# A change to a kernel

A Trainium2 kernel in Tile for eight cores. Each change is traced through the code before it is run; then its result is given, and at the end why.

## The inputs

From the reference program:

~~~python
kernel_name = 'mk_prb_d1_jaxref_r8_ba71ea'
~~~

The reference program's inputs, by name, type and shape, before any split over the cores:

~~~text
L0_attn_x: bfloat16 [4, 512, 256]
L0_attn_pre_norm_w: bfloat16 [256]
L0_attn_w_a: bfloat16 [256, 256]
L0_attn_w_i: bfloat16 [256, 256]
L0_attn_w_v: bfloat16 [256, 256]
L0_attn_out_proj_w: bfloat16 [256, 256]
L0_attn_decay_bias: bfloat16 [256]
L0_attn_ffn_norm_w: bfloat16 [256]
L0_attn_w_gate_up: bfloat16 [256, 2048]
L0_attn_w_down: bfloat16 [1024, 256]
L0_ffn_w_router: bfloat16 [256, 8]
L0_ffn_w_fc: bfloat16 [8, 256, 256]
L0_ffn_w_proj: bfloat16 [8, 256, 256]
~~~

## The kernel

This version passes the check below.

~~~python
import concourse.bass as bass
import concourse.tile as tile
from concourse import mybir
BF = mybir.dt.bfloat16
F32 = mybir.dt.float32
ALU = mybir.AluOpType
ACTF = mybir.ActivationFunctionType
ET = mybir.EngineType
def input_shard_spec():
    return {"L0_attn_x": (("core_a", "core_b"), "hbm", None)}
def kernel(tc, ins, outs):
    nc = tc.nc
    out = outs[0]
    x = ins["L0_attn_x"].rearrange("b (t p) c -> p (b t) c", p=128)
    groups = [list(range(8))]
    V, A, G, T = nc.vector, nc.scalar, nc.gpsimd, nc.tensor
    with (
        tc.sbuf_pool(name="w", bufs=1) as wp,
        tc.sbuf_pool(name="s", bufs=1) as sp,
        tc.sbuf_pool(name="r", bufs=8) as rp,
        tc.psum_pool(name="ps", bufs=6) as pp,
        tc.psum_pool(name="acc", bufs=1) as accp,
        tc.manual_schedule(engines={ET.PE, ET.DVE, ET.Activation}),
    ):
        def ps(dt=F32):
            if dt == F32:
                return pp.tile([128, 2, 256], F32, name="ps")
            return pp.tile([128, 4, 256], BF, name="ps")
        def sb(shape, dt, name):
            return sp.tile(shape, dt, name=name)
        x_sb = sb([128, 2, 256], BF, "x_sb")
        nc.sync.dma_start(x_sb[:], x)
        wr = wp.tile([128, 2, 8], BF, name="wr")
        vecs = sb([128, 3, 2], BF, "vecs")
        with nc.allow_non_contiguous_dma("small vectors"):
            nc.scalar.dma_start(vecs[:, 0, :], ins["L0_attn_pre_norm_w"].rearrange("(k p) -> p k", p=128))
            nc.scalar.dma_start(wr[:], ins["L0_ffn_w_router"].rearrange("(k p) e -> p k e", p=128))
            nc.scalar.dma_start(vecs[:, 1, :], ins["L0_attn_decay_bias"].rearrange("(k p) -> p k", p=128))
            nc.scalar.dma_start(vecs[:, 2, :], ins["L0_attn_ffn_norm_w"].rearrange("(k p) -> p k", p=128))
        w_aiv = wp.tile([128, 3, 2, 256], BF, name="w_aiv")
        for j, n in ((1, "L0_attn_w_i"), (0, "L0_attn_w_a"), (2, "L0_attn_w_v")):
            nc.sync.dma_start(w_aiv[:, j, :, :], ins[n].rearrange("(k p) d -> p k d", p=128))
        wfc = [wp.tile([128, 2, 2, 256], BF, name=f"wfc{q}") for q in range(4)]
        wpj = [wp.tile([128, 2, 2, 256], BF, name=f"wpj{q}") for q in range(4)]
        wo = wp.tile([128, 2, 256], BF, name="wo")
        wgu = [wp.tile([128, 2, 2, 512], BF, name=f"wgu{h}") for h in range(2)]
        wd = wp.tile([128, 8, 256], BF, name="wd")
        def ld_fc(q):
            nc.sync.dma_start(wfc[q][:], ins["L0_ffn_w_fc"][2 * q : 2 * q + 2].rearrange("e (k p) d -> p e k d", p=128))
        def ld_pj(q):
            nc.sync.dma_start(wpj[q][:], ins["L0_ffn_w_proj"][2 * q : 2 * q + 2].rearrange("e (k p) d -> p e k d", p=128))
        ld_fc(0); ld_fc(1); ld_fc(2); ld_pj(0)
        nc.sync.dma_start(wo[:], ins["L0_attn_out_proj_w"].rearrange("(k p) d -> p k d", p=128))
        ld_fc(3); ld_pj(1); ld_pj(2); ld_pj(3)
        gu = ins["L0_attn_w_gate_up"].rearrange("(k p) (g h c) -> p k g h c", p=128, g=2, h=2)
        for h in range(2):
            for k in range(2):
                nc.sync.dma_start(wgu[h][:, k], gu[:, k, :, h, :])
        nc.sync.dma_start(wd[:], ins["L0_attn_w_down"].rearrange("(k p) d -> p k d", p=128))
        pid = V.partition_id()
        dm = sb([128, 512], BF, "dm")
        V.memset(dm[:], 0.0)
        tiny = sb([128, 8], F32, "tiny")
        G.memset(tiny[:], 0.5)
        ones = sb([128, 128], BF, "ones")
        G.memset(ones[:], 1.0)
        ident = sb([128, 128], BF, "ident")
        G.affine_select(out=ident[:], in_=ones[:], compare_op=ALU.is_equal, fill=0.0, base=0, pattern=[[-1, 128]], channel_multiplier=1)
        eps6 = sb([128, 1], F32, "eps6")
        G.memset(eps6[:], 1e-6)
        onef = sb([128, 1], F32, "onef")
        G.memset(onef[:], 1.0)
        d1 = sb([128, 512], F32, "d1")
        G.memset(d1[:], 0.0)
        states = sb([128, 16, 2], F32, "states")
        G.memset(states[:], 0.0)
        qx = sb([128, 2, 4], F32, "qx")
        G.memset(qx[:], 1e-10)
        vf = sb([128, 3, 2], F32, "vf")
        G.tensor_copy(vf[:, 0:2], vecs[:, 0:2])
        A.activation(tiny[:, 0:1], tiny[:, 1:2], ACTF.Sqrt)
        def dummy(n):
            p = ps()
            for _ in range(n):
                T.matmul(p[:].rearrange("p m n -> p (m n)"), dm[:, 0:128], dm[:], start=True, stop=True)
        dummy(3)
        mv = sb([128, 2, 2], F32, "mv")
        sts = [sb([128, 6], F32, f"st{t}") for t in range(2)]
        for t in range(2):
            V.bn_stats(sts[t][:], x_sb[:, t, :])
        for t in range(2):
            V.bn_aggr(mv[:, t, :], sts[t][:])
        sd = sb([128, 2, 2], F32, "sd")
        rg = sb([128, 2, 2], F32, "rg")
        V.tensor_scalar(sd[:, 0, :], mv[:, :, 1], 1e-5, None, ALU.add)
        V.tensor_scalar(sd[:, 1, :], mv[:, :, 1], 1.0 + 1e-6, 1e-11, ALU.mult, ALU.add)
        def transposes(src):
            pt = ps(BF)
            for k in range(2):
                for t in range(2):
                    T.transpose(pt[:, k, t * 128 : t * 128 + 128], src[:, t, k * 128 : k * 128 + 128], ident[:])
            return pt
        ptx = transposes(x_sb)
        xT = sb([128, 2, 256], BF, "xT")
        for k in range(2):
            A.copy(xT[:, k, :], ptx[:, k, :])
        A.activation(sd[:], sd[:], ACTF.Sqrt)
        A.activation(tiny[:, 2:3], tiny[:, 1:2], ACTF.Sigmoid)
        V.reciprocal(rg[:], sd[:])
        hb = sb([128, 2, 256], BF, "hb")
        for t in range(2):
            V.tensor_scalar(hb[:, t, :], x_sb[:, t, :], mv[:, t, 0:1], rg[:, 1, t : t + 1], ALU.subtract, ALU.mult)
        xn = sb([128, 2, 256], F32, "xn")
        xs = sb([128, 2, 256], F32, "xs")
        nmr = sb([128, 2], F32, "nmr")
        pl = ps()
        for t in range(2):
            for k in range(2):
                T.matmul(pl[:, t, 0:8], xT[:, k, t * 128 : t * 128 + 128], wr[:, k, :], start=(k == 0), stop=(k == 1))
        for k in range(2):
            T.matmul(pl[:, 0, 16:24], ones[:], wr[:, k, :], start=(k == 0), stop=(k == 1))
        dummy(2)
        pth = transposes(hb)
        cs = sb([128, 8], F32, "cs")
        V.tensor_copy(cs[:], pl[:, 0, 16:24])
        lg = sb([128, 2, 8], F32, "lg")
        top = sb([128, 2, 8], F32, "top")
        nb = sb([128, 2], F32, "nb")
        r2x = sb([128, 2], F32, "r2x")
        wt = sb([128, 2, 8], BF, "wt")
        sg = sb([128, 2, 8], F32, "sg")
        for t in range(2):
            V.scalar_tensor_tensor(lg[:, t, :], cs[:], mv[:, t, 0:1], pl[:, t, 0:8], ALU.mult, ALU.subtract)
        hT = sb([128, 2, 256], BF, "hT")
        A.activation(hT[:, 1, :], pth[:, 1, :], ACTF.Copy, scale=vf[:, 0, 1:2])
        V.tensor_scalar(hT[:, 0, :], pth[:, 0, :], vf[:, 0, 0:1], None, ALU.mult)
        V.tensor_scalar(lg[:], lg[:], -1.0, None, ALU.mult)
        for t in range(2):
            V.max(top[:, t, :], lg[:, t, :])
        V.tensor_scalar(r2x[:], rg[:, 0, :], 2.0, None, ALU.mult)
        V.tensor_add(nb[:], top[:, :, 0], top[:, :, 1])
        V.scalar_tensor_tensor(nb[:], nb[:], -1.0, rg[:, 0, :], ALU.mult, ALU.mult)
        for t in range(2):
            A.activation(sg[:, t, :], lg[:, t, :], ACTF.Sigmoid, bias=nb[:, t : t + 1], scale=r2x[:, t : t + 1])
        def proj(j):
            p = ps()
            for m in range(2):
                for k in range(2):
                    T.matmul(p[:, m, :], w_aiv[:, j, k, m * 128 : m * 128 + 128], hT[:, k, :], start=(k == 0), stop=(k == 1))
            return p
        xnb = sb([128, 2, 256], BF, "xnb")
        for t in range(2):
            V.tensor_scalar(xnb[:, t, :], x_sb[:, t, :], mv[:, t, 0:1], rg[:, 0, t : t + 1], ALU.subtract, ALU.mult)
        pi = proj(1)
        pa = proj(0)
        pxn = transposes(xnb)
        pv = proj(2)
        ig = sb([128, 512], F32, "ig")
        a = sb([128, 512], F32, "a")
        ac = sb([128, 512], F32, "ac")
        sq = sb([128, 512], F32, "sq")
        A.activation(ig[:], pi[:].rearrange("p m n -> p (m n)"), ACTF.Sigmoid)
        msl = [slice(0, 256), slice(256, 512)]
        for m in range(2):
            A.activation(a[:, msl[m]], pa[:, m, :], ACTF.Sigmoid, bias=vf[:, 1, m : m + 1])
        A.activation(tiny[:, 3:4], tiny[:, 1:2], ACTF.Sqrt)
        for t in range(2):
            V.scalar_tensor_tensor(wt[:, t, :], lg[:, t, :], top[:, t, 1:2], sg[:, t, :], ALU.is_ge, ALU.mult)
        xnT = sb([128, 2, 256], BF, "xnT")
        for k in range(2):
            V.tensor_copy(xnT[:, k, :], pxn[:, k, :])
        d1s = d1[:].rearrange("p (c q) -> p c q", q=64)[:, :, 0]
        acs = ac[:].rearrange("p (c q) -> p c q", q=64)[:, :, 0]
        cp = sb([128, 512], F32, "cp")
        for m in range(2):
            V.tensor_scalar(ac[:, msl[m]], a[:, msl[m]], 1e-10, 1.0, ALU.max, ALU.min)
            G.tensor_mul(sq[:, msl[m]], ac[:, msl[m]], ac[:, msl[m]])
        V.tensor_scalar(d1s, acs, 1e10, None, ALU.mult)
        iv = sb([128, 512], F32, "iv")
        w1 = sb([128, 512], F32, "w1")
        u2 = sb([128, 512], F32, "u2")
        s = sb([128, 512], F32, "s")
        yl = sb([128, 2, 256], BF, "yl")
        mine = sb([128, 2], F32, "mine")
        for m in range(2):
            V.tensor_tensor_scan(cp[:, msl[m]], ac[:, msl[m]], d1[:, msl[m]], 0.0, ALU.mult, ALU.max)
            V.tensor_mul(iv[:, msl[m]], ig[:, msl[m]], pv[:, m, :])
            V.scalar_tensor_tensor(w1[:, msl[m]], cp[:, msl[m]], 1.0, iv[:, msl[m]], ALU.min, ALU.mult)
        for m in range(2):
            A.activation(s[:, msl[m]], sq[:, msl[m]], ACTF.Sqrt, bias=onef[:], scale=-1.0)
            V.scalar_tensor_tensor(u2[:, msl[m]], s[:, msl[m]], 1e-4, w1[:, msl[m]], ALU.max, ALU.mult)
            V.tensor_tensor_scan(yl[:, m, :], ac[:, msl[m]], u2[:, msl[m]], 0.0, ALU.mult, ALU.add)
        V.tensor_copy(mine[:], yl[:, :, 255])
        with tc.collective(replica_groups=groups, shared_outs=[states[:]], sems=1) as cc:
            (recv,) = cc.sems
            inc = cc.remote_dma_broadcast_einops(states[:, 0:8, :], mine[:], remote_sem=recv, repeat="R p f -> S p R f")
            cc.wait_inc(recv, inc, acquire=[states[:]])
        cpe = cp[:].rearrange("p (m j q) -> p m j q", m=2, q=64)
        tot = sb([128, 2, 4], F32, "tot")
        G.tensor_scalar(tot[:], cpe[:, :, :, 63], 1e-10, None, ALU.mult)
        for j in range(1, 4):
            G.tensor_mul(qx[:, :, j], qx[:, :, j - 1], tot[:, :, j - 1])
        P = sb([128, 2, 256], BF, "P")
        for m in range(2):
            G.tensor_mul(P[:, m, :].rearrange("p (j q) -> p j q", q=64), cpe[:, m], qx[:, m, :].unsqueeze(2).to_broadcast([128, 4, 64]))
        r = [None] * 8
        hw = [None] * 8
        wB = [None] * 4
        acc = [accp.tile([128, 256], F32, name=f"acc{t}") for t in range(2)]
        def fc(e):
            q, j = divmod(e, 2)
            ph = ps()
            for m in range(2):
                for k in range(2):
                    T.matmul(ph[:, m, :], wfc[q][:, j, k, m * 128 : m * 128 + 128], xnT[:, k, :], start=(k == 0), stop=(k == 1))
            r[e] = rp.tile([128, 2, 256], BF, name="r")
            A.activation(r[e][:], ph[:], ACTF.Relu)
        def wb(q):
            pw = ps()
            for e in range(2):
                for t in range(2):
                    T.matmul(pw[:, e, t * 128 : t * 128 + 128], wt[:, t, 2 * q + e : 2 * q + e + 1].to_broadcast([128, 128]), ident[:], start=True, stop=True)
            wB[q] = sb([128, 2, 256], BF, f"wB{q}")
            A.copy(wB[q][:], pw[:])
        def hmul(e, eng):
            q, j = divmod(e, 2)
            rw = rp.tile([128, 2, 256], BF, name="rw")
            eng.tensor_mul(rw[:], r[e][:], wB[q][:, j, :].unsqueeze(1).to_broadcast([128, 2, 256]))
            hw[e] = rp.tile([128, 2, 256], BF, name="hw")
            V.tensor_mul(hw[e][:], rw[:], r[e][:])
        def pj(e):
            q, j = divmod(e, 2)
            for t in range(2):
                for k in range(2):
                    T.matmul(acc[t][:], hw[e][:, k, t * 128 : t * 128 + 128], wpj[q][:, j, k, :], start=(e == 0 and k == 0), stop=False, skip_group_check=True)
        fc(0); wb(0); fc(1); fc(2); wb(1); fc(3)
        hmul(0, G); hmul(1, G)
        fc(4); wb(2)
        po = ps()
        for t in range(2):
            for k in range(2):
                T.matmul(po[:, t, :], yl[:, k, t * 128 : t * 128 + 128], wo[:, k, :], start=(t == 0 and k == 0), stop=False, skip_group_check=True)
        hmul(2, V); hmul(3, G)
        pj(0); fc(5); pj(1)
        s_in = sb([128, 2], F32, "s_in")
        idx = nc.s_assert_within(V.snap(pid + 8 - 9 * (pid % 2)), 0, 14)
        V.tensor_copy(s_in[:], states[:, bass.ds(idx, 1), :].rearrange("p a f -> p (a f)"))
        yc = sb([128, 2, 256], BF, "yc")
        for m in range(2):
            V.tensor_scalar(yc[:, m, :], P[:, m, :], s_in[:, m : m + 1], None, ALU.mult)
        for t in range(2):
            for k in range(2):
                T.matmul(po[:, t, :], yc[:, k, t * 128 : t * 128 + 128], wo[:, k, :], start=False, stop=(k == 1), skip_group_check=True)
        for t in range(2):
            G.tensor_scalar(xn[:, t, :], x_sb[:, t, :], mv[:, t, 0:1], None, ALU.subtract)
            G.tensor_scalar(xn[:, t, :], xn[:, t, :], rg[:, 0, t : t + 1], None, ALU.mult)
        x1 = sb([128, 2, 256], F32, "x1")
        h2 = sb([128, 2, 256], BF, "h2")
        xf = sb([128, 2, 256], F32, "xf")
        ssq = sb([128, 2], F32, "ssq")
        junk = sb([128, 2, 256], F32, "junk")
        r2 = sb([128, 2], F32, "r2")
        for t in range(2):
            V.tensor_add(x1[:, t, :], po[:, t, :], xn[:, t, :])
            A.activation(junk[:, t, :], x1[:, t, :], ACTF.Square, accum_out=ssq[:, t : t + 1])
        A.activation(ssq[:], ssq[:], ACTF.Sqrt, bias=eps6[:], scale=1.0 / 256)
        A.activation(tiny[:, 4:5], tiny[:, 1:2], ACTF.Silu)
        V.reciprocal(r2[:], ssq[:])
        for t in range(2):
            V.tensor_scalar(h2[:, t, :], x1[:, t, :], r2[:, t : t + 1], None, ALU.mult)
        G.tensor_copy(vf[:, 2], vecs[:, 2])
        G.tensor_add(xf[:], x1[:], x_sb[:])
        fc(6); wb(3)
        hmul(4, V)
        pj(2); fc(7)
        hmul(5, V)
        pj(3)
        pt2 = transposes(h2)
        h2T = sb([128, 2, 256], BF, "h2T")
        A.activation(h2T[:, 1, :], pt2[:, 1, :], ACTF.Copy, scale=vf[:, 2, 1:2])
        V.tensor_scalar(h2T[:, 0, :], pt2[:, 0, :], vf[:, 2, 0:1], None, ALU.mult)
        hmul(6, V); hmul(7, V)
        for e in range(4, 8):
            pj(e)
        acts = []
        for j in range(4):
            pg, pu = ps(), ps()
            for g, p in ((0, pg), (1, pu)):
                for m in range(2):
                    c0 = ((2 * j + m) % 4) * 128
                    for k in range(2):
                        T.matmul(p[:, m, :], wgu[j // 2][:, k, g, c0 : c0 + 128], h2T[:, k, :], start=(k == 0), stop=(k == 1))
            sl_ = rp.tile([128, 2, 256], BF, name="silu")
            A.activation(sl_[:], pg[:], ACTF.Silu)
            act = sb([128, 2, 256], BF, f"act{j}")
            V.tensor_mul(act[:], sl_[:], pu[:])
            acts.append(act)
        for t in range(2):
            for f in range(8):
                T.matmul(acc[t][:], acts[f // 2][:, f % 2, t * 128 : t * 128 + 128], wd[:, f, :], start=False, stop=(f == 7), skip_group_check=True)
            fin = sb([128, 256], BF, f"fin{t}")
            V.tensor_add(fin[:], acc[t][:], xf[:, t, :])
            every = sb([128, 8, 256], BF, f"every{t}")
            with tc.collective(replica_groups=groups, shared_outs=[every[:]], sems=1, stream=f"g{t}") as cc:
                (recv,) = cc.sems
                inc = cc.remote_dma_broadcast_einops(every[:], fin[:], remote_sem=recv, repeat="R p f -> S p R f")
                cc.wait_inc(recv, inc, acquire=[every[:]])
            nc.sync.dma_start(out.rearrange("b (h t p) c -> p t (b h) c", h=2, t=2)[:, t], every[:])
~~~

## The check

Each version is built for the chip and then run in the instruction-level simulator with its race detector on. The run must end, and the outputs must be finite and agree with the reference within bounds. A version can fail by a data race, a semaphore race, a deadlock, NaN or inf, wrong values, a read of memory that it has not written, or a refusal by the build. The simulator fills memory that was never written with NaN and refuses most reads of bytes that still belong to an earlier tile. Tile gives a tile its slot at its first write; tiles of one tag take their slots in the order in which the code first writes them, while other ready work may be reordered; a deadlock over slots is found when the kernel is built.

## Change 1, to the kernel above

~~~diff
--- before.py
+++ after.py
@@ -20,7 +20,7 @@
         tc.sbuf_pool(name="r", bufs=8) as rp,
         tc.psum_pool(name="ps", bufs=6) as pp,
         tc.psum_pool(name="acc", bufs=1) as accp,
-        tc.manual_schedule(engines={ET.PE, ET.DVE, ET.Activation}),
+        tc.manual_schedule(engines={ET.PE, ET.DVE, ET.Activation, ET.Pool}),
     ):
         def ps(dt=F32):
             if dt == F32:
@@ -33,12 +33,11 @@
         wr = wp.tile([128, 2, 8], BF, name="wr")
         vecs = sb([128, 3, 2], BF, "vecs")
         with nc.allow_non_contiguous_dma("small vectors"):
-            nc.scalar.dma_start(vecs[:, 0, :], ins["L0_attn_pre_norm_w"].rearrange("(k p) -> p k", p=128))
             nc.scalar.dma_start(wr[:], ins["L0_ffn_w_router"].rearrange("(k p) e -> p k e", p=128))
-            nc.scalar.dma_start(vecs[:, 1, :], ins["L0_attn_decay_bias"].rearrange("(k p) -> p k", p=128))
-            nc.scalar.dma_start(vecs[:, 2, :], ins["L0_attn_ffn_norm_w"].rearrange("(k p) -> p k", p=128))
+            for n, name in enumerate(("L0_attn_pre_norm_w", "L0_attn_decay_bias", "L0_attn_ffn_norm_w")):
+                G.dma_start(vecs[:, n, :], ins[name].rearrange("(k p) -> p k", p=128))
         w_aiv = wp.tile([128, 3, 2, 256], BF, name="w_aiv")
-        for j, n in ((1, "L0_attn_w_i"), (0, "L0_attn_w_a"), (2, "L0_attn_w_v")):
+        for j, n in ((0, "L0_attn_w_a"), (1, "L0_attn_w_i"), (2, "L0_attn_w_v")):
             nc.sync.dma_start(w_aiv[:, j, :, :], ins[n].rearrange("(k p) d -> p k d", p=128))
         wfc = [wp.tile([128, 2, 2, 256], BF, name=f"wfc{q}") for q in range(4)]
         wpj = [wp.tile([128, 2, 2, 256], BF, name=f"wpj{q}") for q in range(4)]
@@ -49,15 +48,14 @@
             nc.sync.dma_start(wfc[q][:], ins["L0_ffn_w_fc"][2 * q : 2 * q + 2].rearrange("e (k p) d -> p e k d", p=128))
         def ld_pj(q):
             nc.sync.dma_start(wpj[q][:], ins["L0_ffn_w_proj"][2 * q : 2 * q + 2].rearrange("e (k p) d -> p e k d", p=128))
-        ld_fc(0); ld_fc(1); ld_fc(2); ld_pj(0)
+        ld_fc(0); ld_fc(1); ld_fc(2); ld_pj(0); ld_fc(3)
         nc.sync.dma_start(wo[:], ins["L0_attn_out_proj_w"].rearrange("(k p) d -> p k d", p=128))
-        ld_fc(3); ld_pj(1); ld_pj(2); ld_pj(3)
+        ld_pj(1); ld_pj(2); ld_pj(3)
         gu = ins["L0_attn_w_gate_up"].rearrange("(k p) (g h c) -> p k g h c", p=128, g=2, h=2)
         for h in range(2):
             for k in range(2):
                 nc.sync.dma_start(wgu[h][:, k], gu[:, k, :, h, :])
         nc.sync.dma_start(wd[:], ins["L0_attn_w_down"].rearrange("(k p) d -> p k d", p=128))
-        pid = V.partition_id()
         dm = sb([128, 512], BF, "dm")
         V.memset(dm[:], 0.0)
         tiny = sb([128, 8], F32, "tiny")
@@ -72,18 +70,21 @@
         G.memset(onef[:], 1.0)
         d1 = sb([128, 512], F32, "d1")
         G.memset(d1[:], 0.0)
-        states = sb([128, 16, 2], F32, "states")
-        G.memset(states[:], 0.0)
+        states = sb([128, 8, 2], F32, "states")
         qx = sb([128, 2, 4], F32, "qx")
         G.memset(qx[:], 1e-10)
+        pick = sb([128, 16], F32, "pick")
+        G.memset(pick[:], 0.0)
+        pid = G.partition_id()
+        idx = nc.s_assert_within(G.snap(pid + 8 - 9 * (pid % 2)), 0, 14)
+        G.memset(pick[:, bass.ds(idx, 1)], 1.0)
         vf = sb([128, 3, 2], F32, "vf")
-        G.tensor_copy(vf[:, 0:2], vecs[:, 0:2])
         A.activation(tiny[:, 0:1], tiny[:, 1:2], ACTF.Sqrt)
-        def dummy(n):
+        def dummy(n, cols=512):
             p = ps()
             for _ in range(n):
-                T.matmul(p[:].rearrange("p m n -> p (m n)"), dm[:, 0:128], dm[:], start=True, stop=True)
-        dummy(3)
+                T.matmul(p[:].rearrange("p m n -> p (m n)")[:, 0:cols], dm[:, 0:128], dm[:, 0:cols], start=True, stop=True)
+        dummy(4)
         mv = sb([128, 2, 2], F32, "mv")
         sts = [sb([128, 6], F32, f"st{t}") for t in range(2)]
         for t in range(2):
@@ -92,90 +93,80 @@
             V.bn_aggr(mv[:, t, :], sts[t][:])
         sd = sb([128, 2, 2], F32, "sd")
         rg = sb([128, 2, 2], F32, "rg")
+        V.tensor_scalar(sd[:, 1, :], mv[:, :, 1], 1.0 + 1e-6, 1e-11, ALU.mult, ALU.add)
         V.tensor_scalar(sd[:, 0, :], mv[:, :, 1], 1e-5, None, ALU.add)
-        V.tensor_scalar(sd[:, 1, :], mv[:, :, 1], 1.0 + 1e-6, 1e-11, ALU.mult, ALU.add)
-        def transposes(src):
-            pt = ps(BF)
-            for k in range(2):
-                for t in range(2):
+        def transposes(src, pt=None, ts=range(2)):
+            pt = ps(BF) if pt is None else pt
+            for t in ts:
+                for k in range(2):
                     T.transpose(pt[:, k, t * 128 : t * 128 + 128], src[:, t, k * 128 : k * 128 + 128], ident[:])
             return pt
         ptx = transposes(x_sb)
         xT = sb([128, 2, 256], BF, "xT")
-        for k in range(2):
-            A.copy(xT[:, k, :], ptx[:, k, :])
+        A.copy(xT[:], ptx[:, 0:2, :])
+        dummy(3)
         A.activation(sd[:], sd[:], ACTF.Sqrt)
         A.activation(tiny[:, 2:3], tiny[:, 1:2], ACTF.Sigmoid)
         V.reciprocal(rg[:], sd[:])
         hb = sb([128, 2, 256], BF, "hb")
+        xnb = sb([128, 2, 256], BF, "xnb")
         for t in range(2):
             V.tensor_scalar(hb[:, t, :], x_sb[:, t, :], mv[:, t, 0:1], rg[:, 1, t : t + 1], ALU.subtract, ALU.mult)
+        pth = transposes(hb, ts=(0,))
+        transposes(hb, pth, (1,))
+        G.tensor_copy(vf[:, 0:2], vecs[:, 0:2])
+        pl = ps()[:].rearrange("p m n -> p (m n)")
+        for t in range(2):
+            for k in range(2):
+                T.matmul(pl[:, 8 * t : 8 * t + 8], xT[:, k, t * 128 : t * 128 + 128], wr[:, k, :], start=(k == 0), stop=(k == 1))
+        for k in range(2):
+            T.matmul(pl[:, 16:24], ones[:], wr[:, k, :], start=(k == 0), stop=(k == 1))
+        hT = sb([128, 2, 256], BF, "hT")
+        for t in range(2):
+            V.tensor_scalar(xnb[:, t, :], x_sb[:, t, :], mv[:, t, 0:1], rg[:, 0, t : t + 1], ALU.subtract, ALU.mult)
+            if t == 0:
+                V.tensor_scalar(hT[:, 0, :], pth[:, 0, :], vf[:, 0, 0:1], None, ALU.mult)
+        A.activation(hT[:, 1, :], pth[:, 1, :], ACTF.Copy, scale=vf[:, 0, 1:2])
+        nmean = sb([128, 2], F32, "nmean")
+        G.tensor_scalar(nmean[:], mv[:, :, 0], -1.0, None, ALU.mult)
+        lr = sb([128, 3, 8], F32, "lr")
+        A.copy(lr[:], pl[:, 0:24].rearrange("p (a e) -> p a e", e=8))
+        lg = sb([128, 2, 8], F32, "lg")
+        lg2 = sb([128, 2, 8], F32, "lg2")
+        top = sb([128, 2, 8], F32, "top")
+        dv = sb([128, 2], F32, "dv")
+        w12 = sb([128, 3, 2], F32, "w12")
+        wt = sb([128, 2, 8], BF, "wt")
+        for t in range(2):
+            G.tensor_scalar(lg2[:, t, :], lr[:, 2, :], nmean[:, t : t + 1], None, ALU.mult)
+        G.tensor_add(lg[:], lg2[:], lr[:, 0:2, :])
         xn = sb([128, 2, 256], F32, "xn")
-        xs = sb([128, 2, 256], F32, "xs")
-        nmr = sb([128, 2], F32, "nmr")
-        pl = ps()
-        for t in range(2):
-            for k in range(2):
-                T.matmul(pl[:, t, 0:8], xT[:, k, t * 128 : t * 128 + 128], wr[:, k, :], start=(k == 0), stop=(k == 1))
-        for k in range(2):
-            T.matmul(pl[:, 0, 16:24], ones[:], wr[:, k, :], start=(k == 0), stop=(k == 1))
-        dummy(2)
-        pth = transposes(hb)
-        cs = sb([128, 8], F32, "cs")
-        V.tensor_copy(cs[:], pl[:, 0, 16:24])
-        lg = sb([128, 2, 8], F32, "lg")
-        top = sb([128, 2, 8], F32, "top")
-        nb = sb([128, 2], F32, "nb")
-        r2x = sb([128, 2], F32, "r2x")
-        wt = sb([128, 2, 8], BF, "wt")
-        sg = sb([128, 2, 8], F32, "sg")
-        for t in range(2):
-            V.scalar_tensor_tensor(lg[:, t, :], cs[:], mv[:, t, 0:1], pl[:, t, 0:8], ALU.mult, ALU.subtract)
-        hT = sb([128, 2, 256], BF, "hT")
-        A.activation(hT[:, 1, :], pth[:, 1, :], ACTF.Copy, scale=vf[:, 0, 1:2])
-        V.tensor_scalar(hT[:, 0, :], pth[:, 0, :], vf[:, 0, 0:1], None, ALU.mult)
-        V.tensor_scalar(lg[:], lg[:], -1.0, None, ALU.mult)
-        for t in range(2):
-            V.max(top[:, t, :], lg[:, t, :])
-        V.tensor_scalar(r2x[:], rg[:, 0, :], 2.0, None, ALU.mult)
-        V.tensor_add(nb[:], top[:, :, 0], top[:, :, 1])
-        V.scalar_tensor_tensor(nb[:], nb[:], -1.0, rg[:, 0, :], ALU.mult, ALU.mult)
-        for t in range(2):
-            A.activation(sg[:, t, :], lg[:, t, :], ACTF.Sigmoid, bias=nb[:, t : t + 1], scale=r2x[:, t : t + 1])
         def proj(j):
             p = ps()
             for m in range(2):
                 for k in range(2):
                     T.matmul(p[:, m, :], w_aiv[:, j, k, m * 128 : m * 128 + 128], hT[:, k, :], start=(k == 0), stop=(k == 1))
             return p
-        xnb = sb([128, 2, 256], BF, "xnb")
-        for t in range(2):
-            V.tensor_scalar(xnb[:, t, :], x_sb[:, t, :], mv[:, t, 0:1], rg[:, 0, t : t + 1], ALU.subtract, ALU.mult)
+        pxn = transposes(xnb)
+        pa = proj(0)
         pi = proj(1)
-        pa = proj(0)
-        pxn = transposes(xnb)
         pv = proj(2)
+        xnT = sb([128, 2, 256], BF, "xnT")
+        V.tensor_copy(xnT[:], pxn[:, 0:2, :])
+        for t in range(2):
+            V.max(top[:, t, :], lg[:, t, :])
         ig = sb([128, 512], F32, "ig")
         a = sb([128, 512], F32, "a")
         ac = sb([128, 512], F32, "ac")
         sq = sb([128, 512], F32, "sq")
+        msl = [slice(0, 256), slice(256, 512)]
+        for m in range(2):
+            A.activation(a[:, msl[m]], pa[:, m, :], ACTF.Sigmoid, bias=vf[:, 1, m : m + 1])
+        G.tensor_sub(dv[:], top[:, :, 0], top[:, :, 1])
+        G.tensor_mul(dv[:], dv[:], rg[:, 0, :])
+        A.activation(w12[:, 0, :], dv[:], ACTF.Sigmoid)
         A.activation(ig[:], pi[:].rearrange("p m n -> p (m n)"), ACTF.Sigmoid)
-        msl = [slice(0, 256), slice(256, 512)]
-        for m in range(2):
-            A.activation(a[:, msl[m]], pa[:, m, :], ACTF.Sigmoid, bias=vf[:, 1, m : m + 1])
         A.activation(tiny[:, 3:4], tiny[:, 1:2], ACTF.Sqrt)
-        for t in range(2):
-            V.scalar_tensor_tensor(wt[:, t, :], lg[:, t, :], top[:, t, 1:2], sg[:, t, :], ALU.is_ge, ALU.mult)
-        xnT = sb([128, 2, 256], BF, "xnT")
-        for k in range(2):
-            V.tensor_copy(xnT[:, k, :], pxn[:, k, :])
-        d1s = d1[:].rearrange("p (c q) -> p c q", q=64)[:, :, 0]
-        acs = ac[:].rearrange("p (c q) -> p c q", q=64)[:, :, 0]
-        cp = sb([128, 512], F32, "cp")
-        for m in range(2):
-            V.tensor_scalar(ac[:, msl[m]], a[:, msl[m]], 1e-10, 1.0, ALU.max, ALU.min)
-            G.tensor_mul(sq[:, msl[m]], ac[:, msl[m]], ac[:, msl[m]])
-        V.tensor_scalar(d1s, acs, 1e10, None, ALU.mult)
         iv = sb([128, 512], F32, "iv")
         w1 = sb([128, 512], F32, "w1")
         u2 = sb([128, 512], F32, "u2")
@@ -183,27 +174,31 @@
         yl = sb([128, 2, 256], BF, "yl")
         mine = sb([128, 2], F32, "mine")
         for m in range(2):
+            G.tensor_mul(sq[:, msl[m]], a[:, msl[m]], a[:, msl[m]])
+        G.tensor_scalar(w12[:, 1, :], w12[:, 0, :], -1.0, 1.0, ALU.mult, ALU.add)
+        G.tensor_sub(w12[:, 2, :], w12[:, 0, :], w12[:, 1, :])
+        for t in range(2):
+            G.tensor_scalar(lg2[:, t, :], lg[:, t, :], top[:, t, 1:2], w12[:, 1, t : t + 1], ALU.is_ge, ALU.mult)
+            G.tensor_scalar(lg[:, t, :], lg[:, t, :], top[:, t, 0:1], w12[:, 2, t : t + 1], ALU.is_ge, ALU.mult)
+        G.tensor_add(wt[:], lg[:], lg2[:])
+        d1v = d1[:].rearrange("p (c q) -> p c q", q=64)[:, :, 0]
+        acv = ac[:].rearrange("p (c q) -> p c q", q=64)[:, :, 0]
+        cp = sb([128, 512], F32, "cp")
+        for m in range(2):
+            V.tensor_scalar(ac[:, msl[m]], a[:, msl[m]], 1e-10, 1.0, ALU.max, ALU.min)
+            V.tensor_scalar(d1v[:, 4 * m : 4 * m + 4], acv[:, 4 * m : 4 * m + 4], 1e10, None, ALU.mult)
             V.tensor_tensor_scan(cp[:, msl[m]], ac[:, msl[m]], d1[:, msl[m]], 0.0, ALU.mult, ALU.max)
+        for m in range(2):
             V.tensor_mul(iv[:, msl[m]], ig[:, msl[m]], pv[:, m, :])
+        for m in range(2):
             V.scalar_tensor_tensor(w1[:, msl[m]], cp[:, msl[m]], 1.0, iv[:, msl[m]], ALU.min, ALU.mult)
         for m in range(2):
             A.activation(s[:, msl[m]], sq[:, msl[m]], ACTF.Sqrt, bias=onef[:], scale=-1.0)
             V.scalar_tensor_tensor(u2[:, msl[m]], s[:, msl[m]], 1e-4, w1[:, msl[m]], ALU.max, ALU.mult)
             V.tensor_tensor_scan(yl[:, m, :], ac[:, msl[m]], u2[:, msl[m]], 0.0, ALU.mult, ALU.add)
         V.tensor_copy(mine[:], yl[:, :, 255])
-        with tc.collective(replica_groups=groups, shared_outs=[states[:]], sems=1) as cc:
-            (recv,) = cc.sems
-            inc = cc.remote_dma_broadcast_einops(states[:, 0:8, :], mine[:], remote_sem=recv, repeat="R p f -> S p R f")
-            cc.wait_inc(recv, inc, acquire=[states[:]])
-        cpe = cp[:].rearrange("p (m j q) -> p m j q", m=2, q=64)
-        tot = sb([128, 2, 4], F32, "tot")
-        G.tensor_scalar(tot[:], cpe[:, :, :, 63], 1e-10, None, ALU.mult)
-        for j in range(1, 4):
-            G.tensor_mul(qx[:, :, j], qx[:, :, j - 1], tot[:, :, j - 1])
-        P = sb([128, 2, 256], BF, "P")
-        for m in range(2):
-            G.tensor_mul(P[:, m, :].rearrange("p (j q) -> p j q", q=64), cpe[:, m], qx[:, m, :].unsqueeze(2).to_broadcast([128, 4, 64]))
         r = [None] * 8
+        rw = [None] * 8
         hw = [None] * 8
         wB = [None] * 4
         acc = [accp.tile([128, 256], F32, name=f"acc{t}") for t in range(2)]
@@ -222,82 +217,97 @@
                     T.matmul(pw[:, e, t * 128 : t * 128 + 128], wt[:, t, 2 * q + e : 2 * q + e + 1].to_broadcast([128, 128]), ident[:], start=True, stop=True)
             wB[q] = sb([128, 2, 256], BF, f"wB{q}")
             A.copy(wB[q][:], pw[:])
-        def hmul(e, eng):
+        def rmul(e, eng):
             q, j = divmod(e, 2)
-            rw = rp.tile([128, 2, 256], BF, name="rw")
-            eng.tensor_mul(rw[:], r[e][:], wB[q][:, j, :].unsqueeze(1).to_broadcast([128, 2, 256]))
+            rw[e] = rp.tile([128, 2, 256], BF, name="rw")
+            eng.tensor_mul(rw[e][:], r[e][:], wB[q][:, j, :].unsqueeze(1).to_broadcast([128, 2, 256]))
+        def hmul(e):
             hw[e] = rp.tile([128, 2, 256], BF, name="hw")
-            V.tensor_mul(hw[e][:], rw[:], r[e][:])
-        def pj(e):
+            V.tensor_mul(hw[e][:], rw[e][:], r[e][:])
+        def pj(e, ts=range(2)):
             q, j = divmod(e, 2)
+            for t in ts:
+                for k in range(2):
+                    T.matmul(acc[t][:], hw[e][:, k, t * 128 : t * 128 + 128], wpj[q][:, j, k, :], start=(e == 0 and k == 0), stop=False, skip_group_check=True)
+        fc(0); wb(0); fc(1); fc(2); wb(1); fc(3); fc(4); wb(2)
+        for t in range(2):
+            G.tensor_scalar(xn[:, t, :], x_sb[:, t, :], mv[:, t, 0:1], rg[:, 0, t : t + 1], ALU.subtract, ALU.mult)
+        cpe = cp[:].rearrange("p (m j q) -> p m j q", m=2, q=64)
+        tot = sb([128, 2, 4], F32, "tot")
+        with tc.collective(replica_groups=groups, shared_outs=[states[:]], sems=1) as cc:
+            (recv,) = cc.sems
+            inc = cc.remote_dma_broadcast_einops(states[:], mine[:], remote_sem=recv, repeat="R p f -> S p R f")
+            G.tensor_scalar(tot[:], cpe[:, :, :, 63], 1e-10, None, ALU.mult)
+            for j in range(1, 4):
+                G.tensor_mul(qx[:, :, j], qx[:, :, j - 1], tot[:, :, j - 1])
+            P = sb([128, 2, 256], BF, "P")
+            for m in range(2):
+                G.tensor_mul(P[:, m, :].rearrange("p (j q) -> p j q", q=64), cpe[:, m], qx[:, m, :].unsqueeze(2).to_broadcast([128, 4, 64]))
+            po = ps()
             for t in range(2):
                 for k in range(2):
-                    T.matmul(acc[t][:], hw[e][:, k, t * 128 : t * 128 + 128], wpj[q][:, j, k, :], start=(e == 0 and k == 0), stop=False, skip_group_check=True)
-        fc(0); wb(0); fc(1); fc(2); wb(1); fc(3)
-        hmul(0, G); hmul(1, G)
-        fc(4); wb(2)
-        po = ps()
-        for t in range(2):
-            for k in range(2):
-                T.matmul(po[:, t, :], yl[:, k, t * 128 : t * 128 + 128], wo[:, k, :], start=(t == 0 and k == 0), stop=False, skip_group_check=True)
-        hmul(2, V); hmul(3, G)
-        pj(0); fc(5); pj(1)
+                    T.matmul(po[:, t, :], yl[:, k, t * 128 : t * 128 + 128], wo[:, k, :], start=(t == 0 and k == 0), stop=False, skip_group_check=True)
+            rmul(0, V); hmul(0); rmul(1, V); hmul(1); rmul(2, V); hmul(2); rmul(3, V); hmul(3)
+            rmul(4, G)
+            pj(0); fc(5); pj(1); fc(6); wb(3); pj(2); pj(3); fc(7)
+            cc.wait_inc(recv, inc, acquire=[states[:]])
         s_in = sb([128, 2], F32, "s_in")
-        idx = nc.s_assert_within(V.snap(pid + 8 - 9 * (pid % 2)), 0, 14)
-        V.tensor_copy(s_in[:], states[:, bass.ds(idx, 1), :].rearrange("p a f -> p (a f)"))
+        jk = sb([128, 8], F32, "jk")
         yc = sb([128, 2, 256], BF, "yc")
         for m in range(2):
-            V.tensor_scalar(yc[:, m, :], P[:, m, :], s_in[:, m : m + 1], None, ALU.mult)
-        for t in range(2):
-            for k in range(2):
-                T.matmul(po[:, t, :], yc[:, k, t * 128 : t * 128 + 128], wo[:, k, :], start=False, stop=(k == 1), skip_group_check=True)
-        for t in range(2):
-            G.tensor_scalar(xn[:, t, :], x_sb[:, t, :], mv[:, t, 0:1], None, ALU.subtract)
-            G.tensor_scalar(xn[:, t, :], xn[:, t, :], rg[:, 0, t : t + 1], None, ALU.mult)
+            V.scalar_tensor_tensor(jk[:], states[:, :, m], 1.0, pick[:, 0:8], ALU.mult, ALU.mult, accum_out=s_in[:, m : m + 1])
         x1 = sb([128, 2, 256], F32, "x1")
         h2 = sb([128, 2, 256], BF, "h2")
+        h2T = sb([128, 2, 256], BF, "h2T")
         xf = sb([128, 2, 256], F32, "xf")
         ssq = sb([128, 2], F32, "ssq")
-        junk = sb([128, 2, 256], F32, "junk")
+        junk = sb([128, 2, 256], BF, "junk")
         r2 = sb([128, 2], F32, "r2")
+        tk = [slice(0, 128), slice(128, 256)]
+        for t in range(2):
+            for m in range(2):
+                V.tensor_scalar(yc[:, m, tk[t]], P[:, m, tk[t]], s_in[:, m : m + 1], None, ALU.mult)
+        for t in range(2):
+            for k in range(2):
+                T.matmul(po[:, t, :], yc[:, k, tk[t]], wo[:, k, :], start=False, stop=(k == 1), skip_group_check=True)
         for t in range(2):
             V.tensor_add(x1[:, t, :], po[:, t, :], xn[:, t, :])
             A.activation(junk[:, t, :], x1[:, t, :], ACTF.Square, accum_out=ssq[:, t : t + 1])
-        A.activation(ssq[:], ssq[:], ACTF.Sqrt, bias=eps6[:], scale=1.0 / 256)
+            A.activation(ssq[:, t : t + 1], ssq[:, t : t + 1], ACTF.Sqrt, bias=eps6[:], scale=1.0 / 256)
         A.activation(tiny[:, 4:5], tiny[:, 1:2], ACTF.Silu)
-        V.reciprocal(r2[:], ssq[:])
-        for t in range(2):
+        hmul(4)
+        rmul(5, G)
+        G.tensor_copy(vf[:, 2], vecs[:, 2])
+        rmul(6, G)
+        G.tensor_add(xf[:], x1[:], x_sb[:])
+        pj(4)
+        pt2 = ps(BF)
+        for t in range(2):
+            V.reciprocal(r2[:, t : t + 1], ssq[:, t : t + 1])
             V.tensor_scalar(h2[:, t, :], x1[:, t, :], r2[:, t : t + 1], None, ALU.mult)
-        G.tensor_copy(vf[:, 2], vecs[:, 2])
-        G.tensor_add(xf[:], x1[:], x_sb[:])
-        fc(6); wb(3)
-        hmul(4, V)
-        pj(2); fc(7)
-        hmul(5, V)
-        pj(3)
-        pt2 = transposes(h2)
-        h2T = sb([128, 2, 256], BF, "h2T")
-        A.activation(h2T[:, 1, :], pt2[:, 1, :], ACTF.Copy, scale=vf[:, 2, 1:2])
-        V.tensor_scalar(h2T[:, 0, :], pt2[:, 0, :], vf[:, 2, 0:1], None, ALU.mult)
-        hmul(6, V); hmul(7, V)
-        for e in range(4, 8):
-            pj(e)
-        acts = []
-        for j in range(4):
+            transposes(h2, pt2, (t,))
+        for t in range(2):
+            for k in range(2):
+                V.tensor_scalar(h2T[:, k, tk[t]], pt2[:, k, tk[t]], vf[:, 2, k : k + 1], None, ALU.mult)
+        hmul(5)
+        rmul(7, V)
+        hmul(6); hmul(7)
+        acts = [[None] * 2 for _ in range(2)]
+        def gate_up(t, h):
             pg, pu = ps(), ps()
             for g, p in ((0, pg), (1, pu)):
-                for m in range(2):
-                    c0 = ((2 * j + m) % 4) * 128
+                p = p[:].rearrange("p m n -> p (m n)")
+                for f in range(4):
                     for k in range(2):
-                        T.matmul(p[:, m, :], wgu[j // 2][:, k, g, c0 : c0 + 128], h2T[:, k, :], start=(k == 0), stop=(k == 1))
-            sl_ = rp.tile([128, 2, 256], BF, name="silu")
-            A.activation(sl_[:], pg[:], ACTF.Silu)
-            act = sb([128, 2, 256], BF, f"act{j}")
-            V.tensor_mul(act[:], sl_[:], pu[:])
-            acts.append(act)
-        for t in range(2):
-            for f in range(8):
-                T.matmul(acc[t][:], acts[f // 2][:, f % 2, t * 128 : t * 128 + 128], wd[:, f, :], start=False, stop=(f == 7), skip_group_check=True)
+                        T.matmul(p[:, f * 128 : f * 128 + 128], wgu[h][:, k, g, f * 128 : f * 128 + 128], h2T[:, k, tk[t]], start=(k == 0), stop=(k == 1))
+            sl_ = rp.tile([128, 512], BF, name="silu")
+            A.activation(sl_[:], pg[:].rearrange("p m n -> p (m n)"), ACTF.Silu)
+            acts[t][h] = sb([128, 512], BF, f"act{t}{h}")
+            V.tensor_mul(acts[t][h][:], sl_[:], pu[:].rearrange("p m n -> p (m n)"))
+        def down(t, fs=range(8)):
+            for f in fs:
+                T.matmul(acc[t][:], acts[t][f // 4][:, (f % 4) * 128 : (f % 4) * 128 + 128], wd[:, f, :], start=False, stop=(f == 7), skip_group_check=True)
+        def finish(t):
             fin = sb([128, 256], BF, f"fin{t}")
             V.tensor_add(fin[:], acc[t][:], xf[:, t, :])
             every = sb([128, 8, 256], BF, f"every{t}")
@@ -306,3 +316,13 @@
                 inc = cc.remote_dma_broadcast_einops(every[:], fin[:], remote_sem=recv, repeat="R p f -> S p R f")
                 cc.wait_inc(recv, inc, acquire=[every[:]])
             nc.sync.dma_start(out.rearrange("b (h t p) c -> p t (b h) c", h=2, t=2)[:, t], every[:])
+        gate_up(0, 0)
+        pj(5, (0,)); pj(6, (0,)); pj(7, (0,))
+        gate_up(0, 1)
+        gate_up(1, 0)
+        down(0)
+        finish(0)
+        gate_up(1, 1)
+        pj(5, (1,)); pj(6, (1,)); pj(7, (1,))
+        down(1)
+        finish(1)
~~~

### Trace

1. The diff in order.
- ET.Pool joins `manual_schedule`, so GpSimd keeps code order.
- `vecs` loads move to the Pool queue, and weight loads are reordered.
- `states` shrinks to 8 slots and loses its memset. `pick` (16 wide) and a dynamic Pool memset are new.
- `dummy`, `transposes`, the xT copy and the `pl` layout change.
- Router arithmetic moves to GpSimd (`nmean`, `lr`, `lg2`, `dv`, `w12`).
- `sq` is taken from `a`; scans and `d1` are split per half.
- `hmul` splits into `rmul` and `hmul`. The states collective now encloses compute.
- `s_in` becomes an accumulating product with `pick`; the norm goes per token half.
- `gate_up`, `down` and `finish` work per token half.

2. Does `pick` select what the old index selected? `idx` is `pid + 8 - 9 * (pid % 2)`. pid 0 gives 8, pid 1 gives 0, pid 4 gives 12, pid 7 gives 6. Even cores set a column in 8..14, outside `pick[:, 0:8]`, so their mask is zero. Odd cores select pid-1. The old tile held zeros in 8..15, so the result is the same. Width 16 covers index 14. The two memsets share a tile on one engine, and each Q7 core serves its own partitions.

3. Is `states` fully written before it is read? The broadcast `repeat="R p f -> S p R f"` fills all eight R slots. `acquire=[states[:]]` precedes both reads of `states[:, :, m]`. No stale slot can meet the multiply by zero, so NaN times zero does not arise.

4. Is `scalar_tensor_tensor(..., accum_out=s_in...)` legal, and does it sum? The inputs are SBUF fp32 [128,8] on both sides, starting at partition 0, with immediate 1.0. The Trainium skill describes VectorE ops that also write out their accumulator as a main instruction plus an accumulator read, but it does not state the fold for this op. A sum gives the selected entry; a product would give zero. This stays the least certain line on the page.

5. Router values. `lg2 = lr[:,2] * nmean` is minus mean times column sum, and adding `lr[:,0:2]` gives the old `lg` after its negation. `dv` is (top1 - top2) times rg, so `w12[:,0] = sigmoid(dv)`. The old weight for the winner was sigmoid(2·rg·l1 - rg·(l1+l2)), which is the same number. Row 1 is 1 - w, and row 2 is w - (1 - w). Top1 collects w, top2 collects 1 - w, others zero. `lg2` reads `lg` before `lg` is overwritten. All operands are SBUF, so GpSimd meets no PSUM; `A.copy(lr...)` does the evacuation.

6. `pl` holds columns 0:8, 8:16 and 16:24 in one bank. Each start clears the bank's bits, but every group finishes its k=1 matmul before the next start, so no partial sum is overwritten.

7. `sq` from unclipped `a`: a sigmoid does not exceed 1, so 1 - a² stays nonnegative in exact arithmetic. The lower clip of 1e-10 changes nothing visible. The `d1v` columns 4m..4m+3 are the chunk starts of half m, written before that half's scan.

8. PSUM slots, tag ps, six of them. First writes: dummy 0, ptx 1, dummy 2, pth 3, pl 4, pxn 5, pa 6, pi 7, pv 8, fc0 9, wb0 10, fc1 11, fc2 12, wb1 13, fc3 14, fc4 15, wb2 16, po 17, fc5 18, fc6 19, wb3 20, fc7 21, pt2 22, then gate_up 23..30. Taking each tile to wait for the one six back: pa needs dummy 0, which has no reader. pi needs the xT copy. fc0 needs the hT readers, and wb0 needs `lr`. fc3 needs the `iv` multiplies, which need `ig` on ACT, issued before any Relu. The middle one, fc5, needs fc2's Relu. Tile 23 needs both `x1` adds, which precede gate_up. Tile 29 needs the Silu of tile 23. No tile waits on a later one.

9. Could the four ordered queues form a cycle? GpSimd: `dv` waits for V.max, which waits for `lg` on GpSimd earlier. `sq` waits for ACT's `a`, and `w12[:,1]` waits for ACT's `w12[:,0]`, which waits for `dv`. ACT's `s` waits for `sq`, placed before the `w12` work. VectorE's `u2` waits for `s`. PE's wb(0) waits for `wt`. Every edge points forward in code.

10. Inside the collective, `rmul(4, G)` needs r[4] and wB[2], both ACT work from before the block. pj(3) needs hw[3], on VectorE before `s_in`. PE's fc(7) needs no state. If the wait sits on Pool, the later `rmul(5, G)`, `vf[:, 2]`, `rmul(6, G)` and `xf` merely follow it. Each core sends before it waits, so no cross-core cycle appears. How the collective block treats enclosed compute is not printed.

11. Pool tags: r, rw and hw have eight tiles each for eight slots, and silu has four, so nothing is reused. `rw[e]` is kept by name until `hmul(e)`: rmul 0–3 on V, 4, 5, 6 on G, 7 on V, each before its hmul.

12. acc: `start` fires only for e=0, k=0 in each acc tile. pj(0..4) cover both halves; 5, 6, 7 come once with (0,) before down(0) and once with (1,) before down(1). Both halves receive eight experts. `fin0` reads acc0 while PE may write acc1: the skill's collision rule is per bank, and the padded acc tiles take separate banks.

13. po: only t=0, k=0 starts; t=1 finds its bits clear and overwrites, as the skill states for a bank's later group. The second round adds with start False. `yc[:, m, tk[t]]` is written for both m before the matmuls of that t.

14. gate_up indices: feature block h·4+f reads `wgu[h][:, k, g, f*128...]`, and down reads `acts[t][f // 4]` at (f % 4)·128 against `wd[:, f, :]`. f=0, 5 and 7 give (0,0), (1,128) and (1,384), matching. The multiply takes one PSUM operand, `pu`.

15. pt2 receives t=0 transposes, then t=1, then VectorE reads; a transpose overwrites and nothing accumulates there. pth has VectorE and ACT readers in one bank, which Tile serialises. `vf[:, 2]` is written by GpSimd before h2T, and `vf[:, 0:2]` before hT.

16. `junk` in BF is never read, and `ssq` stays fp32, the accumulator adding fp32 results. GpSimd's fused `xn` uses two [P,1] scalars, both F32.

17. Weighing: no ordering, slot or index fault was found. The riskiest new access is the masked read of `states`, closed by `cc.wait_inc(recv, inc, acquire=[states[:]])`; the remaining doubt is the fold of `accum_out`, which would give wrong values if not a sum. The forecast is a pass.

Verdict before the run: it passes the check (chance of passing: 77 in 100).

### Result

The version passed the check.

## Why change 1 passed

A near version read memory that it had not written, or went out of bounds:

~~~text
concourse.bass_interp.WorkerFailure: Worker process crashed during simulation: 1 (exit code 1), 2 (exit code 1), 3 (exit code 1), 4 (exit code 1), 5 (exit code 1), 6 (exit code 1), 7 (exit code 1), 8 (exit code 1)
Worker 1 raised RuntimeError: Attempt to read data for psum tensor ps_236 (id: 5) accessed memory that's partially uninitialized
(The other workers' errors are in this exception's `raised`, and on stderr.)
~~~

From that version to this one:

~~~diff
--- before.py
+++ after.py
@@ -116,10 +116,10 @@
         transposes(hb, pth, (1,))
         G.tensor_copy(vf[:, 0:2], vecs[:, 0:2])
-        pl = ps()
+        pl = ps()[:].rearrange("p m n -> p (m n)")
         for t in range(2):
             for k in range(2):
-                T.matmul(pl[:, t, 0:8], xT[:, k, t * 128 : t * 128 + 128], wr[:, k, :], start=(k == 0), stop=(k == 1))
+                T.matmul(pl[:, 8 * t : 8 * t + 8], xT[:, k, t * 128 : t * 128 + 128], wr[:, k, :], start=(k == 0), stop=(k == 1))
         for k in range(2):
-            T.matmul(pl[:, 0, 16:24], ones[:], wr[:, k, :], start=(k == 0), stop=(k == 1))
+            T.matmul(pl[:, 16:24], ones[:], wr[:, k, :], start=(k == 0), stop=(k == 1))
         hT = sb([128, 2, 256], BF, "hT")
         for t in range(2):
@@ -130,6 +130,6 @@
         nmean = sb([128, 2], F32, "nmean")
         G.tensor_scalar(nmean[:], mv[:, :, 0], -1.0, None, ALU.mult)
-        lr = sb([128, 2, 24], F32, "lr")
-        A.copy(lr[:], pl[:, :, 0:24])
+        lr = sb([128, 3, 8], F32, "lr")
+        A.copy(lr[:], pl[:, 0:24].rearrange("p (a e) -> p a e", e=8))
         lg = sb([128, 2, 8], F32, "lg")
         lg2 = sb([128, 2, 8], F32, "lg2")
@@ -139,6 +139,6 @@
         wt = sb([128, 2, 8], BF, "wt")
         for t in range(2):
-            G.tensor_scalar(lg2[:, t, :], lr[:, 0, 16:24], nmean[:, t : t + 1], None, ALU.mult)
-        G.tensor_add(lg[:], lg2[:], lr[:, :, 0:8])
+            G.tensor_scalar(lg2[:, t, :], lr[:, 2, :], nmean[:, t : t + 1], None, ALU.mult)
+        G.tensor_add(lg[:], lg2[:], lr[:, 0:2, :])
         xn = sb([128, 2, 256], F32, "xn")
         def proj(j):
~~~

The easiest place to break is the router copy out of PSUM. The original kernel read only what it had written: `pl[:, 0, 16:24]` and `pl[:, t, 0:8]`. The changed code evacuates the router block in one copy, `A.copy(lr[:], pl[:, 0:24]...)`, so every column it names must have been written.

Here that holds. `pl` is flattened to 512 columns. `pl[:, 8 * t : 8 * t + 8]` writes 0:8 and 8:16, `pl[:, 16:24]` writes the rest, and the copy reads exactly 0:24.

The near version wrote `pl[:, t, 0:8]` and `pl[:, 0, 16:24]`, flat columns 0:8, 256:264 and 16:24. It copied `pl[:, :, 0:24]`, flat 0:24 and 256:280. That is 48 columns read with 24 written; 8:16 and 264:280 were not. The message's `ps_236`, "partially uninitialized", names no instruction, but `pl` is the only PSUM tile whose lines differ between the two versions, and the version with those lines changed passed. The unwritten columns would have gone into `lr`, but no later printed line used them, as only `lr[:, 0, 16:24]` and `lr[:, :, 0:8]` were read.

The deciding rule, that a read of never-written PSUM is refused, comes from the stated check and the message. Whether a chip would object was not run.

The trace in hindsight. The forecast was right. Step 6 came nearest: it lists columns 0:8, 8:16 and 16:24 but tests accumulation only, never that the copy's 0:24 is fully covered, which is the real risk. Step 17 named the masked `states` read instead.

Step 1 is false in "Router arithmetic moves to GpSimd (`nmean`, `lr`, `lg2`, `dv`, `w12`)": `lr` comes from `A.copy`, and `w12[:, 0, :]` from `A.activation`. It is also false in "scans and `d1` are split per half" as to the scans: the kernel above already ran both scans per `msl[m]`, and only the `d1` seed was split.

Step 10 left the wait's engine open; by default `cc.wait_inc` holds no engine, and later accesses of `states` wait. On step 4's doubt, the pass agrees with `accum_out` folding as a sum in the simulator; the bounds of the comparison are not printed. Step 8's slot count recounts correctly, 0 to 30.

To carry over. When several small PSUM reads are merged into one wide copy, list the columns the matmuls write and check that they cover every column the copy reads, gaps included, even if nothing later uses those columns.
